# A change to a kernel

A Trainium2 kernel in raw Bass. Each change is traced through the code before it is run; then its result is given, and at the end why.

## The inputs

From the reference program:

~~~python
kernel_name = 'mk_flamingo_gated_d1_seqx_r4_dd8f09'
~~~

The reference program's inputs, by name, type and shape:

~~~text
x: float32 [8, 256, 256]
ctx_1024: float32 [8, 120, 256]
g_xattn: float32 [1]
g_ffn: float32 [1]
L0_xattn_Wq: float32 [256, 16, 16]
L0_xattn_Wk: float32 [256, 4, 16]
L0_xattn_Wv: float32 [256, 4, 16]
L0_xattn_Wo: float32 [16, 256]
L0_ffn_gate_w: float32 [8, 256]
L0_ffn_gate_up_proj: float32 [8, 2048, 256]
L0_ffn_down_proj: float32 [8, 256, 1024]
~~~

## The kernel

This version passes the check below. Parts that the changes do not touch are left out, as marked.

~~~python
from contextlib import ExitStack
import numpy as np
import concourse.bass as bass
from concourse import mybir
F32 = mybir.dt.float32
F32R = mybir.dt.float32r
BF16 = mybir.dt.bfloat16
I32 = mybir.dt.int32
U32 = mybir.dt.uint32
ALU = mybir.AluOpType
ACT = mybir.ActivationFunctionType
AX = mybir.AxisListType
P = 128
B, S, D = 8, 256, 256
A = 120
KVH, GROUPS, HD = 4, 4, 16
E, I = 8, 1024
T = B * S
NT = T // P
TB = S // P
KC = D // P
HR = 2 * HD
EPS = 1e-5
LEAD = 2
NBLK = (2 * T + LEAD * P + E * (P - 1)) // P
NCOL = NBLK + 5
# ... lines 27 to 32 left out
RING = 4
# ... lines 34 to 38 left out
SLOTS = E * CAP // P
BEGINS = SLOTS + 2
META = E
XW = D + E + 2
RSTD, SHIFT = E, E + 1
KEEP = 16
SETS = ((0, 1), (2, 3), (4, 5), (6,), (7,))
KEYS = ((0, 1), (1, 4), (4, 8))
SET_OF = {b: g for g, s in enumerate(SETS) for b in s}
ENDS = {s[-1]: g for g, s in enumerate(SETS)}
NS = len(SETS)
LEAD_SET = 1
assert E * (P - 1) + LEAD * P < CAP and FULL % 2 == 0 and LEAD == 2
PAIR = KVH // 2
RANK_AT = KVH * A
QUAD = P // KVH
assert HD + E <= QUAD and A < P
# ... lines 56 to 68 stand in the diff
        at += n
    return at
NCONST = _const_columns()
NKV = 2 * KC * P + KC * KVH * HD + KC * E + 2
NWQ = KC * GROUPS * P
def build_program(nc, x_d, xT_d, ctx_d, kvw_d, wq_d, wo_d, woT_d, gu_d, dn_d, const_d, out_d):
    rows_d = nc.dram_tensor("rows_scratch", (T + P, XW), F32, kind="Internal").ap()
    ctx = ExitStack()
    with ctx:
        def sb(name, shape, dt=F32):
            return ctx.enter_context(nc.sbuf_tensor(name, shape, dt))
        def sem(name):
            return ctx.enter_context(nc.semaphore(name))
# ... lines 82 to 92 left out
        area = sb("area", [P, KC * B * A])
# ... lines 94 to 100 left out
        mv2 = sb("mv2", [P, NT, 2])
# ... lines 102 to 131 left out
        token_lead = sb("token_lead", [P, LEAD], I32)
# ... lines 133 to 137 left out
        slot, place = slot_f[:, 0, :, :], slot_f[:, 1, :, :]
        value = sb("value", [P, NT, 2])
        token_at = sb("token_at", [P, SLOTS], I32)
        index_in = sb("index_in", [P, RING], I32)
        index_out = sb("index_out", [P, RING + 1], I32)
        ends_f = sb("ends_f", [P, E])
        nblk = sb("nblk", [P, E])
# ... lines 145 to 159 stand in the diff
        early = gu[:, 1, :, :].rearrange("p q n -> p (q n)").bitcast(F32)
        kbd = early[:, 0:B * PAIR * A].rearrange("p (b h a) -> p b h a", b=B, h=PAIR)
        krot = early[:, B * PAIR * A:B * (PAIR + 1) * A].rearrange("p (b a) -> p b a", b=B)
# ... lines 163 to 165 left out
        at = probs_at + 2 * TB * KVH * A
        probsT = early[0:A, at:at + KVH * S].rearrange("p (h s) -> p h s", h=KVH)
        assert at + KVH * S <= 2 * GU
        hits = dn[:, 1, :, :].rearrange("p q n -> p (q n)")
        at = DEPTH * PICKS * (BEGINS)
# ... lines 171 to 180 stand in the diff
        at += 2 * XW
        meta = late[:, at:at + KEEP * META]
        at += KEEP * META
        xs = late[:, at:at + D]
# ... lines 185 to 196 left out
        misc = ctx.enter_context(nc.psum_tensor("misc", [P, 512], F32))
        qbank = ctx.enter_context(nc.psum_tensor("qbank", [P, 512], F32))
        sc = ctx.enter_context(nc.psum_tensor("sc", [P, TB, 512], F32))
        pT = ctx.enter_context(nc.psum_tensor("pT", [P, TB, 512], F32))
        att = ctx.enter_context(nc.psum_tensor("att", [P, TB, 512], F32))
        bank = [misc[:, :], qbank[:, :]] + [sc[:, i, :] for i in range(TB)] + [pT[:, i, :] for i in range(TB)] + [att[:, i, :] for i in range(TB)]
        o_ps, rden_ps = misc[:, 0:S], misc[:, S:2 * S]
        def score_ps(j, hh):
# ... lines 205 to 210 stand in the diff
            a, b = CONSTS[name]
            return const[0:n, a:b]
        ident = c("ident")
        const_in, masks_in, wkv_in, wq_in, wo_in, woT_in = (
            sem(n) for n in ("const_in", "masks_in", "wkv_in", "wq_in", "wo_in", "woT_in"))
        ctx_in = [sem(f"ctx_in{g}") for g in range(3)]
        xT_in = [sem(f"xT_in{g}") for g in range(4)]
        x_in = [sem(f"x_in{b}") for b in range(B)]
        dve_step, pool_step, fills = sem("dve_step"), sem("pool_step"), sem("fills")
        wq_summed, col_psum, wq_ready, gc_ready, wog_psum, wo_ready, tanh_ready = (
            sem(n) for n in ("wq_summed", "col_psum", "wq_ready", "gc_ready", "wog_psum", "wo_ready", "tanh_ready"))
        spread_ready, rden_psum, rden_copied = sem("spread_ready"), sem("rden_psum"), sem("rden_copied")
        k_psum, krot_ready, kbd_ready, v_psum, v_ready = (sem(n) for n in ("k_psum", "krot_ready", "kbd_ready", "v_psum", "v_ready"))
        moments1, moments2, rs_ready, rstd2_ready = (
            sem(n) for n in ("moments1", "moments2", "rs_ready", "rstd2_ready"))
        q_psum, qrot_ready, s_psum, shift_ready, exp_done = (
            sem(n) for n in ("q_psum", "qrot_ready", "s_psum", "shift_ready", "exp_done"))
        pT_psum, pT_copied, o_psum, oT_ready, att_psum, top_done, x2_ready = (
            sem(n) for n in ("pT_psum", "pT_copied", "o_psum", "oT_ready", "att_psum",
                             "top_done", "x2_ready"))
        chosen_ready, rank_psum, slot_ready, value_ready, gap_ready, odds_ready, row_ready = (
            sem(n) for n in ("chosen_ready", "rank_psum", "slot_ready", "value_ready", "gap_ready", "odds_ready",
                             "row_ready"))
# ... lines 234 to 244 stand in the diff
        weights_kept, index_kept, index_settled, y_added, y_free = (
            sem(n) for n in ("weights_kept", "index_kept", "index_settled", "y_added", "y_free"))
        den_made, weight_made = sem("den_made"), sem("weight_made")
        x_staged, xT_made, xT_hi, xT_split = (sem(n) for n in ("x_staged", "xT_made", "xT_hi", "xT_split"))
        gu_made, silu_made, h_made, hT_made, hT_hi, hT_split, y_made, y_out = (
            sem(n) for n in ("gu_made", "silu_made", "h_made", "hT_made", "hT_hi", "hT_split", "y_made", "y_out"))
        block = ctx.enter_context(nc.Block())
        def x_bank(s):
            return bank[4] if isinstance(s, int) and s == 0 else bank[7]
# ... lines 254 to 265 left out
        def tiles_of(g):
            return TB * SETS[g][0], TB * (SETS[g][-1] + 1)
        x_v = x_d[0:T, :].rearrange("(t p) d -> p t d", p=P)
        SPAN = 2 * S
# ... lines 270 to 326 left out
        def _(pool):
# ... lines 328 to 338 left out
            def split_low(e, p):
                pool.wait_ge(w_hi, 3 * e + (p + 1))
                where = e & 1
                nc.gpsimd.tensor_tensor(piece_of(where, 1, p), wraw[:, p * PIECE:(p + 1) * PIECE],
                                        piece_of(where, 0, p), ALU.subtract).then_inc(w_lo, 1)
# ... lines 344 to 348 left out
            n_step = [0]
            def power(var, b, n, out, sig):
                tmp = vareps[:, n_step[0] % 4, 0:TB * n]
                n_step[0] += 1
                nc.gpsimd.tensor_scalar(tmp, var[:, TB * b:TB * (b + n), 1], EPS, None, ALU.add).then_inc(pool_step, 1)
                pool.wait_ge(pool_step, n_step[0])
                nc.gpsimd.tensor_tensor(out, tmp, expo[:, 0:1].broadcast_to([P, TB * n]), ALU.pow).then_inc(sig, n)
# ... lines 356 to 358 left out
            def second_norm(g):
                a, n = SETS[g][0], len(SETS[g])
                pool.wait_ge(moments2, TB * (a + n))
                rstd = x[:, TB * a:TB * (a + n), D + RSTD]
                power(mv2, a, n, rstd, rstd2_ready)
                pool.wait_ge(rstd2_ready, 2 * a + n)
                tmp = mean_rstd[:, g % 2, 0:TB * n]
                n_step[0] += 1
                nc.gpsimd.tensor_tensor(tmp, mv2[:, TB * a:TB * (a + n), 0], rstd, ALU.mult).then_inc(pool_step, 1)
# ... lines 368 to 378 stand in the diff
                                        ALU.mult).then_inc(pool_step, 1)
                pool.wait_ge(pool_step, n_step[0])
                nc.gpsimd.tensor_tensor(x[:, a:z, D:D + E], wpart[:, 0:n, 0, :], wpart[:, 0:n, 1, :], ALU.add)\
                  .then_inc(row_ready, 1)
            def place_values(g):
                a, z = tiles_of(g)
                pool.wait_ge(slot_ready, g + 1)
                nc.gpsimd.tensor_tensor(
# ... lines 387 to 396 stand in the diff
                ins.then_inc(hits_ready, 1)
            def column(s):
                return pool.value_load(tab[0:1, 4, bass.ds(s, 1)], min_val=0, max_val=SLOTS - 1)
            def keep_index(into, s, i):
                nc.gpsimd.tensor_copy(into[:, i:i + 1], token_at[:, bass.ds(column(s), 1)]).then_inc(index_kept, 1)
            def gather(s, q, index, ready=T):
                if not isinstance(s, int) or s >= 2:
                    pool.wait_ge(x_staged, s - 1)
# ... lines 405 to 411 stand in the diff
                pool.wait_ge(lead_rows_out, 16 * (LEAD_SET + 1))
                for s in range(LEAD):
                    gather(s, s % 2, token_lead[:, s:s + 1], ready=S * (SETS[LEAD_SET][-1] + 1))
            score_scale(0, 1)
            score_scale(1, 1)
            score_scale(2, 2)
            pool.wait_ge(masks_in, 16)
            split_low_first(0)
# ... lines 420 to 433 stand in the diff
                if t == 4:
# ... lines 435 to 442 stand in the diff
                nc.gpsimd.indirect_dma_start(
                    out=out_d, out_offset=bass.IndirectOffsetOnAxis(ap=index, axis=0),
                    in_=y[:, r, :], in_offset=None, compute_op=ALU.add).then_inc(y_added, 16)
# ... lines 446 to 449 left out
            def end_pieces(s):
                v = pool.value_load(tab[0:1, 2, bass.ds(s, 1)], min_val=0, max_val=CODES)
                with pool.If(v > 0):
# ... lines 453 to 478 stand in the diff
                scatter(s - 1, r, index_out[:, r:r + 1])
                gather(s + 4, here % 2, index_in[:, here:here + 1])
# ... lines 481 to 496 stand in the diff
            def steps_while_used(s, r, n):
                used = pool.value_load(tab[0:1, 3, bass.ds(s, 1)], min_val=0, max_val=1)
                with pool.If(used > 0):
# ... lines 500 to 514 left out
        def _(act):
# ... lines 516 to 526 left out
            def split_high(e, p):
                act.wait_ge(w_in[p], (e + 1) * 16)
                where = e & 1
                nc.scalar.activation(piece_of(where, 0, p), wraw[:, p * PIECE:(p + 1) * PIECE],
                                     ACT.Copy).then_inc(w_hi, 1)
# ... lines 532 to 558 left out
            def place_keys(g):
# ... lines 560 to 562 left out
                for hh in range(KVH):
                    rows = slice(HR * hh, HR * (hh + 1))
                    ins = nc.scalar.activation(kbd[rows, b0:b1, hh % PAIR, :], krot[rows, b0:b1, :], ACT.Copy)
                ins.then_inc(kbd_ready, 1)
            def second_odds(g):
                act.wait_ge(gap_ready, g + 1)
                act.wait_ge(rstd2_ready, 2 * SETS[g][0] + len(SETS[g]))
                for t in range(TB * SETS[g][0], TB * (SETS[g][-1] + 1)):
                    ins = nc.scalar.activation(odds[:, t, :], gaps[:, t, :], ACT.Exp, scale=x[:, t, D + RSTD:D + RSTD + 1])
                ins.then_inc(odds_ready, 1)
            def stage(s, q):
                act.wait_ge(x_loaded[q], 16 * ((s >> 1) + 1))
                nc.scalar.activation(xs[:, :], xg[:, q, 0:D], ACT.Identity, scale=xg[:, q, D + RSTD:D + RSTD + 1],
                                     bias=xg[:, q, D + SHIFT:D + SHIFT + 1]).then_inc(x_staged, 1)
                nc.scalar.activation(meta[:, bass.ds((s & (KEEP - 1)) * META, META)], xg[:, q, D:D + META], ACT.Copy)\
                  .then_inc(weights_kept, 1)
            def x_high(s, par):
                act.wait_ge(xT_made, s + 1)
                nc.scalar.activation(xT[:, par, 0, :, :].rearrange("p c t -> p (c t)"), x_bank(s)[:, 0:D],
                                     ACT.Copy).then_inc(xT_hi, 1)
            place_keys(0)
            exponentials(0, 0)
            exponentials(0, 1)
            copy_v(1, 0, B, pT[0:A, 1, 0:B * KVH * HD])
            place_keys(1)
# ... lines 588 to 608 stand in the diff
                    act.wait_ge(h_made, 2 * s + hf - 1)
                nc.scalar.activation(silu[:, hf, :], bank[2 * hf][:, :], ACT.Silu).then_inc(silu_made, 1)
            def h_high(s, hf):
                act.wait_ge(hT_made, 2 * s + hf + 1)
                nc.scalar.activation(hT[:, hf, 0, :], bank[4 + hf][:, :], ACT.Copy).then_inc(hT_hi, 1)
# ... lines 614 to 625 left out
            def step(s, par):
                gate(s, 0)
                h_high(s - 1, 1)
                x_high(s + 1, 1 - par)
                stage(s + 2, par)
                middle_piece(s)
# ... lines 632 to 639 stand in the diff
            h_high(0, 0)
# ... lines 641 to 650 stand in the diff
            act.wait_ge(tables_ready, 1)
            with act.Fori(0, PAIRS) as i:
                step(i * 2 + LEAD, 0)
# ... lines 654 to 669 left out
        def _(pe):
            wka_v, wkb_v, wv_v, gw_v = (w.rearrange("p (c n) -> p c n", c=KC) for w in (wka, wkb, wv, gw))
            def project_keys(g, to_a, to_b):
# ... lines 673 to 676 left out
                for to, w in ((to_a, wka_v), (to_b, wkb_v)):
                    for k in range(KC):
                        mm = nc.tensor.matmul(to[:, 0:z - a], w[:, k, :], ctxT[:, k, a:z],
                                              start=(k == 0), stop=(k == KC - 1))
                mm.then_inc(k_psum, 1)
            def project_values(b0, b1, to):
                for b in range(b0, b1):
                    for k in range(KC):
                        mm = nc.tensor.matmul(to[:, (b - b0) * 64:(b - b0 + 1) * 64], ctxT[:, k, b * A:(b + 1) * A],
# ... lines 686 to 734 left out
            def attend(b, j):
# ... lines 736 to 741 left out
                mm = nc.tensor.matmul(att[:, j, 0:D + E], oT[:, P * j:P * (j + 1)], wo[:, :], start=True, stop=True)
                if j == TB - 1:
                    mm.then_inc(att_psum, 1)
            def ranks(g):
# ... lines 746 to 765 left out
                for t in range(a, z):
                    later = a + wide - (t + 1)
                    if later:
                        nc.tensor.matmul(rank_ps[:, t + 1 - a:wide, :].rearrange("p t e -> p (t e)"), ones_bf[:, :],
                                         chosen[:, t:t + 1, :].broadcast_to([P, later, E]), start=False, stop=False)
# ... lines 771 to 791 stand in the diff
            project_keys(0, att[:, 0, :], att[:, 1, :])
            for k in range(KC):
                nc.tensor.matmul(misc[:, P:P + E], ones[:, :], gw_v[:, k, :], start=(k == 0), stop=(k == KC - 1))
            pe.wait_ge(wq_summed, 1)
            for k in range(KC):
                mm = nc.tensor.matmul(misc[:, 0:P], ones[:, :], wq[:, k, :], start=(k == 0), stop=(k == KC - 1))
            mm.then_inc(col_psum, 1)
# ... lines 799 to 802 left out
            for k in range(KC):
                mm = nc.tensor.matmul(misc[:, WOG_AT:WOG_AT + E], woT[:, k, :], gc[:, k, :],
# ... lines 805 to 812 left out
            for t in range(B + 1):
# ... lines 814 to 836 left out
                    for j in range(TB):
                        attend(t - 1, j)
                if t < B:
# ... lines 840 to 846 stand in the diff
                if not isinstance(s, int) or s >= 1:
# ... lines 848 to 853 stand in the diff
                        for n, col in ((0, hf * HALF), (1, I + hf * HALF)):
                            mm = nc.tensor.matmul(bank[2 * hf + n][:, :], xT[:, par, xp, k, :],
                                                  gu_part(where, wp, k * 2 * I + col, HALF),
                                                  start=(k == 0 and xp == 0 and wp == 0), stop=(k == KC - 1 and xp == 1))
                mm.then_inc(gu_made, 1)
            def transpose_h(s, hf):
                pe.wait_ge(h_made, 2 * s + hf + 1)
                if not isinstance(s, int) or s >= 1:
                    pe.wait_ge(hT_split, 2 * s + hf - 1)
                for j in range(JH):
                    mm = nc.tensor.transpose(bank[4 + hf][:, j * P:(j + 1) * P], h[:, hf, j * P:(j + 1) * P], ident)
                mm.then_inc(hT_made, 1)
            def contract(s, hf, e):
# ... lines 867 to 870 left out
                for j in range(JH):
                    for hp, wp in ((0, 0), (0, 1), (1, 0)):
                        mm = nc.tensor.matmul(bank[6][:, 0:D], hT[:, hf, hp, j * P:(j + 1) * P],
# ... lines 874 to 876 left out
                if hf == 1:
                    mm.then_inc(y_made, 1)
            def expert_of(s):
                return pe.value_load(tab[0:1, 0, bass.ds(s, 1)], min_val=0, max_val=E - 1)
            def step(s, par):
# ... lines 882 to 884 left out
                transpose_h(s - 1, 1)
                contract(s - 1, 0, e_before)
                transpose_x(s + 1)
# ... lines 888 to 918 stand in the diff
            def steps_while_used(i, u):
                s = i * 4 + (FULL + u)
                used = pe.value_load(tab[0:1, 3, bass.ds(s, 1)], min_val=0, max_val=1)
# ... lines 922 to 933 left out
        def _(dve):
            V = nc.vector
            n_step = [0]
            def link(ins):
                n_step[0] += 1
                ins.then_inc(dve_step, 1)
                dve.wait_ge(dve_step, n_step[0])
# ... lines 941 to 947 left out
            def first_moments(b):
                dve.wait_ge(x_in[b], 16)
                moments(b, stats, mv, moments1)
# ... lines 951 to 1020 left out
            def add_residual(b):
                rows = x[:, TB * b:TB * b + TB, 0:D]
                V.tensor_tensor(rows, att[:, :, 0:D], rows, ALU.add).then_inc(x2_ready, 1)
            def second_moments(b):
                dve.wait_ge(x2_ready, b + 1)
                moments(b, stats2, mv2, moments2)
# ... lines 1027 to 1030 left out
            def ranks_of_picks(g):
                a, z = tiles_of(g)
                n = z - a
                dve.wait_ge(rank_psum, g + 1)
                link(V.tensor_tensor(prod[:, 0:n, :, :], pick[:, a:z, :, :],
                                     rank_ps[:, 0:n, :].rearrange("p t (o e) -> p t o e", o=1).broadcast_to([P, n, 2, E]),
                                     ALU.mult))
# ... lines 1038 to 1040 left out
            def slots(g):
                a, z = tiles_of(g)
                n = z - a
                whole = lambda ap, i: ap[:, i, a:z, :].rearrange("p t k -> p (t k)")
                with nc.allow_low_precision(reason="whole numbers below 2 ** 24"):
                    link(V.tensor_reduce(whole(slot_i, 0), prod[:, 0:n, :, :].rearrange("p t k e -> p (t k) e"),
                                         AX.X, ALU.add))
                link(V.tensor_scalar(whole(slot_i, 1), whole(slot_i, 0), P - 1, None, ALU.bitwise_and))
                V.tensor_copy(slot_f[:, :, a:z, :], slot_i[:, :, a:z, :]).then_inc(slot_ready, 1)
            def mark_slots(b):
                dve.wait_ge(slot_ready, SET_OF[b] + 1)
                if b >= DEPTH:
                    dve.wait_ge(inverted, b - DEPTH + 1)
                V.tensor_tensor(upto[:, b % DEPTH, :, :],
# ... lines 1055 to 1068 stand in the diff
                    link(V.tensor_copy(from_begin, inv_ps))
                else:
                    link(V.tensor_tensor(from_begin, inv_ps, from_begin, ALU.add))
            def find_tokens():
                add_places(NS - 1)
                V.scalar_tensor_tensor(out=token_at[:, :], in0=from_begin[:, 0:SLOTS], scalar=c("filler"),
                                       in1=from_begin[:, 1:SLOTS + 1], op0=ALU.add, op1=ALU.subtract).then_inc(token_at_ready, 1)
            def x_low(s, par):
                dve.wait_ge(xT_hi, s + 1)
                V.tensor_tensor(xT[:, par, 1, :, :].rearrange("p c t -> p (c t)"), x_bank(s)[:, 0:D],
                                xT[:, par, 0, :, :].rearrange("p c t -> p (c t)"), ALU.subtract).then_inc(xT_split, 1)
# ... lines 1080 to 1149 left out
            for t in range(B + 1):
                ranked = ENDS.get(t - 2)
# ... lines 1152 to 1163 left out
                if t == 0:
                    rope_keys(2)
                    first_moments(2)
                    first_moments(3)
                    dve.wait_ge(masks_in, 16)
                    link(V.tensor_copy(before_bf[:, :], c("before")))
# ... lines 1170 to 1180 stand in the diff
                        add_places(ENDS[t - 4])
                        if ENDS[t - 4] == LEAD_SET:
                            V.scalar_tensor_tensor(out=token_lead[:, :], in0=from_begin[:, 0:LEAD], scalar=c("filler"),
                                                   in1=from_begin[:, 1:LEAD + 1], op0=ALU.add, op1=ALU.subtract)\
                             .then_inc(lead_ready, 1)
                    if t == B:
                        logit_gap(NS - 1)
# ... lines 1188 to 1257 stand in the diff
                h_low(s - 1, 1)
                x_low(s + 1, 1 - par)
                product(s, 1)
# ... lines 1261 to 1277 left out
def shape_constants():
    out = np.zeros((P, NCONST), np.float32)
    def put(name, value):
        a, b = CONSTS[name]
        out[:, a:b] = value
# ... lines 1283 to 1285 left out
    row = np.arange(P) % HR
# ... lines 1287 to 1291 left out
    put("ksin", sign * sin[:A, d // 2].T)
    put("before", np.arange(P)[:, None] < np.arange(P)[None, :])
    put("prio", E - np.arange(E)[None, :])
# ... lines 1295 to 1302 stand in the diff
    put("filler", np.arange(P)[:, None])
    e = np.arange(E)
    leads = e <= E - 2
# ... lines 1306 to 1309 left out
def kernel(**inputs):
# ... lines 1311 to 1332 left out
    rows = np.zeros((T + P, XW), np.float32)
# ... lines 1334 to 1354 left out
~~~

## The check

Each version is built for the chip and then run in the instruction-level simulator with its race detector on. The run must end, and the outputs must be finite and agree with the reference within bounds. A version can fail by a data race, a semaphore race, a deadlock, NaN or inf, wrong values, a read of memory that it has not written, or a refusal by the build. The simulator fills memory that was never written with NaN and refuses most reads of bytes that still belong to an earlier tile. The race detector takes semaphore waits and drains, with what follows from them, as order. Queue order serves between TensorE's matmuls and transposes, except in the row-tile case below; on another engine it does not order a compute instruction's write after an earlier compute instruction's read, whatever the distance. It also counts as data races, when nothing orders them, two engines on one PSUM bank and 32-partition quadrant, reads included; two matmuls from different row tiles of one tiling mode into one bank and quadrant; and two Pool instructions in which different Q7 cores both read or both write the same 16 partitions, the cores being counted from each operand's start partition. A wait on an engine's compute instruction covers its earlier compute instructions. Most reads of SBUF or PSUM bytes last written under another tensor's name are refused, padding included.

## Change 1, to the kernel above

~~~diff
--- before.py
+++ after.py
@@ -56,13 +56,12 @@
 INV_AT = D + E
 PICKS = 2 * TB
 DEPTH = 4
-BY_POOL = 2
 WOG_AT = 160
 CONSTS = {}
 def _const_columns():
     at = 0
     for name, n in (("ident", P), ("kcos", A), ("ksin", A), ("rope", S), ("before", P), ("prio", E),
-                    ("base", E), ("limits", E * NT), ("earlier", E * E), ("blocks", NCOL),
+                    ("base", E), ("limits", E * NT), ("upto_it", E * E), ("row", 1), ("row_above", 1),
                     ("first", E), ("alone", E), ("second", E), ("place", P), ("begin", BEGINS), ("token", NT),
                     ("filler", 1)):
         CONSTS[name] = (at, at + n)
@@ -145,15 +144,14 @@
         startblk = sb("startblk", [P, E])
         endblk = sb("endblk", [P, E])
         skip = sb("skip", [P, E])
-        piece_at = sb("piece_at", [P, 2, E])
-        piece_code = sb("piece_code", [P, 2, E])
-        tabf = sb("tabf", [P, 4, NCOL])
+        code_first = sb("code_first", [P, E])
+        code_second = sb("code_second", [P, E])
+        by_row = sb("by_row", [P, 4, E])
+        row_sum = sb("row_sum", [P, 4])
+        tab_rows = sb("tab_rows", [P, 5])
         tab = sb("tab", [P, 5, NCOL], I32)
         last_block = sb("last_block", [P, 1], I32)
         count_area = area[:, 0:E * NT]
-        by_block = area[:, E * NT:E * NT + NCOL * E].rearrange("p (s e) -> p s e", e=E)
-        by_base = area[:, E * NT + NCOL * E:E * NT + 2 * NCOL * E].rearrange("p (s e) -> p s e", e=E)
-        by_piece = area[:, E * NT + 2 * NCOL * E:E * NT + 4 * NCOL * E].rearrange("p (n s e) -> p n s e", n=2, e=E)
         wraw = sb("wraw", [P, GU + DN])
         gu = sb("gu", [P, 2, 2, GU], F32R)
         dn = sb("dn", [P, 2, 2, DN], F32R)
@@ -171,10 +169,9 @@
         upto = hits[:, 0:at].rearrange("p (q i n) -> p q i n", q=DEPTH, i=PICKS)
         places = [hits[:, at + q * PICKS * P:at + (q + 1) * PICKS * P] for q in range(DEPTH - 1)]
         assert at + (DEPTH - 1) * PICKS * P <= 2 * DN
-        at = E * NT + 2 * NCOL * E
-        at += 2 * NCOL * E
+        at = E * NT
         from_begin = area[:, at:at + BEGINS]
-        assert at + BEGINS <= KC * B * A and PICKS * P <= 2 * NCOL * E
+        assert at + BEGINS <= KC * B * A
         late = xT_all[:, :, :].rearrange("p k n -> p (k n)")
         at = 0
         xg = late[:, at:at + 2 * XW].rearrange("p (q n) -> p q n", q=2)
@@ -205,6 +202,7 @@
             at = (PAIR * j + hh % PAIR) * A
             return sc[:, hh // PAIR, at:at + A]
         inv_ps = att[:, 0, INV_AT:INV_AT + BEGINS]
+        tab_ps = misc[0:1, 0:5 * NCOL]
         count_ps = sc[:, 1, RANK_AT:RANK_AT + E]
         rank_ps = sc[:, 0, RANK_AT:RANK_AT + 4 * E].rearrange("p (t e) -> p t e", e=E)
         def c(name, n=P):
@@ -234,11 +232,11 @@
         hits_ready, last_hits, upto_ready, inverted, token_at_ready, rows_out, rows_filler, out_init, zero_out = (
             sem(n) for n in ("hits_ready", "last_hits", "upto_ready", "inverted", "token_at_ready", "rows_out", "rows_filler",
                              "out_init", "zero_out"))
-        bases_ready, experts_ready, tables_ready, all_landed = (
-            sem(n) for n in ("bases_ready", "experts_ready", "tables_ready", "all_landed"))
+        rows_tabled, tab_psum, tables_ready, all_landed = (
+            sem(n) for n in ("rows_tabled", "tab_psum", "tables_ready", "all_landed"))
+        loads_ended = sem("loads_ended")
         hole_ready, lead_ready, lead_rows_out, ends_read, lead_expert_set = (
             sem(n) for n in ("hole_ready", "lead_ready", "lead_rows_out", "ends_read", "lead_expert_set"))
-        loads_ended = sem("loads_ended")
         w_in = [sem(f"w_in{p}") for p in range(3)]
         w_hi, w_lo, w_lo_first = sem("w_hi"), sem("w_lo"), sem("w_lo_first")
         x_loaded = [sem(f"x_loaded{p}") for p in range(2)]
@@ -368,11 +366,18 @@
                 pool.wait_ge(pool_step, n_step[0])
                 nc.gpsimd.tensor_scalar(x[:, TB * a:TB * (a + n), D + SHIFT], tmp, -1.0, None, ALU.mult)\
                   .then_inc(rstd2_ready, n)
+            def rstd_alone(g):
+                a, n = SETS[g][0], len(SETS[g])
+                pool.wait_ge(moments2, TB * (a + n))
+                pool.wait_ge(rstd2_ready, 2 * a)
+                power(mv2, a, n, x[:, TB * a:TB * (a + n), D + RSTD], rstd2_ready)
             def share_out(g):
                 a, z = tiles_of(g)
                 n = z - a
                 pool.wait_ge(chosen_ready, g + 1)
                 pool.wait_ge(odds_ready, g + 1)
+                if g >= 1:
+                    pool.wait_ge(row_ready, g)
                 n_step[0] += 1
                 nc.gpsimd.tensor_tensor(wpart[:, 0:n, :, :], pick[:, a:z, :, :],
                                         odds[:, a:z, :].rearrange("p t (k o) -> p t k o", o=1).broadcast_to([P, n, 2, E]),
@@ -387,10 +392,10 @@
                     value[:, a:z, :], c("token")[:, a:z].rearrange("p (t o) -> p t o", o=1).broadcast_to([P, z - a, 2]),
                     place[:, a:z, :], ALU.subtract).then_inc(value_ready, 1)
                 pool.wait_ge(value_ready, g + 1)
-            def mark_places(b, n):
+            def mark_places(b):
                 if b >= DEPTH:
                     pool.wait_ge(inverted, b - DEPTH + 1)
-                for i in range(n):
+                for i in range(PICKS):
                     t, k = TB * b + i // 2, i % 2
                     ins = nc.gpsimd.tensor_scalar(at_place[b % DEPTH][:, i, :], c("place"), place[:, t, k:k + 1],
                                                   value[:, t, k:k + 1], ALU.is_equal, ALU.mult)
@@ -405,7 +410,7 @@
                     pool.wait_ge(weights_kept, s - 1)
                 pool.sem_inc(index_settled, 1)
                 nc.gpsimd.indirect_dma_start(out=xg[:, q, :], out_offset=None, in_=rows_d[0:P + ready, :],
-                                             in_offset=bass.IndirectOffsetOnAxis(ap=index, axis=0))                  .then_inc(x_loaded[q], 16)
+                                             in_offset=bass.IndirectOffsetOnAxis(ap=index, axis=0)).then_inc(x_loaded[q], 16)
             def gather_lead():
                 pool.wait_ge(lead_ready, 1)
                 pool.wait_ge(rows_filler, 16)
@@ -420,14 +425,23 @@
             for t in range(1, B + 1):
                 if t in (2, 4):
                     score_scale(t + 2, 2)
-                if t - 2 in ENDS:
-                    share_out(ENDS[t - 2])
+                if t == B:
+                    place_values(NS - 2)
+                    share_out(NS - 2)
+                    rstd_alone(NS - 1)
+                elif t == B - 1:
+                    place_values(NS - 3)
+                    gather_lead()
+                    mark_places(B - 4)
+                    rstd_alone(NS - 2)
+                    mark_places(B - 3)
+                    share_out(NS - 3)
+                elif t - 2 in ENDS:
                     place_values(ENDS[t - 2])
                     for b in SETS[ENDS[t - 2]]:
-                        mark_places(b, PICKS)
-                        if b == 4:
-                            gather_lead()
-                if t - 1 in ENDS:
+                        mark_places(b)
+                    share_out(ENDS[t - 2])
+                if t - 1 in ENDS and t < B - 1:
                     second_norm(ENDS[t - 1])
                 if t in (1, 4):
                     split_low_first(1 if t == 1 else 2)
@@ -435,8 +449,6 @@
                     pool.wait_ge(w_lo_first, 3 * (PIECE // CHUNK))
                     pool.sem_inc(w_lo, 3)
             share_out(NS - 1)
-            place_values(NS - 1)
-            mark_places(B - 1, BY_POOL)
             def scatter(n, r, index):
                 pool.wait_ge(y_out, n + 1)
                 pool.sem_inc(index_settled, 1)
@@ -453,26 +465,8 @@
                     for p in range(3):
                         with pool.If((v & (1 << p)) > 0):
                             split_low((v >> 3) + 1, p)
-            nc.gpsimd.tensor_copy(index_out[:, 0:1], token_lead[:, 0:1]).then_inc(index_kept, 1)
-            pool.wait_ge(token_at_ready, 1)
-            pool.wait_ge(rows_out, 16 * (NS - 1 - LEAD_SET))
-            pool.wait_ge(bases_ready, 1)
-            for s in range(LEAD, RING):
-                keep_index(index_in, s, s)
-            pool.wait_ge(index_kept, 3)
-            for s in range(LEAD, RING):
-                gather(s, s % 2, index_in[:, s:s + 1])
-            split_low(1, 0)
-            keep_index(index_in, RING, 0)
-            pool.wait_ge(index_kept, 4)
-            gather(RING, 0, index_in[:, 0:1])
-            keep_index(index_in, RING + 1, 1)
-            pool.wait_ge(zero_out, 16)
-            pool.wait_ge(out_init, 16 * B)
             def step(s, r, lead=False):
-                if lead:
-                    split_low(1, 1)
-                else:
+                if not lead:
                     middle_piece(s)
                 pool.wait_ge(index_kept, s * 2 + 3)
                 here, ahead = (r + 1) % RING, (r + 2) % RING
@@ -481,16 +475,30 @@
                 keep_index(index_out, s, here)
                 keep_index(index_in, s + 5, ahead)
                 if lead:
+                    split_low(1, 1)
                     split_low(1, 2)
                 else:
                     end_pieces(s)
                 pool.wait_ge(y_added, 16 * s)
                 pool.sem_inc(y_free, 1)
+            nc.gpsimd.tensor_copy(index_out[:, 0:1], token_lead[:, 0:1]).then_inc(index_kept, 1)
+            pool.wait_ge(rows_out, 16 * (NS - 1 - LEAD_SET))
+            pool.wait_ge(tables_ready, 1)
+            for s in range(LEAD, RING):
+                keep_index(index_in, s, s)
+            pool.wait_ge(index_kept, 3)
+            for s in range(LEAD, RING):
+                gather(s, s % 2, index_in[:, s:s + 1])
+            keep_index(index_in, RING, 0)
+            pool.wait_ge(index_kept, 4)
+            gather(RING, 0, index_in[:, 0:1])
+            keep_index(index_in, RING + 1, 1)
+            split_low(1, 0)
+            pool.wait_ge(zero_out, 16)
+            pool.wait_ge(out_init, 16 * B)
             SURE = (FULL - 1) // RING
             for u in range(RING):
                 step(u + 1, u, lead=(u + 1 < LEAD))
-                if u + 1 < LEAD:
-                    pool.wait_ge(tables_ready, 1)
             with pool.Fori(1, SURE) as i:
                 for u in range(RING):
                     step(i * RING + (u + 1), u)
@@ -588,21 +596,23 @@
             for t in range(B + 1):
                 if t < B:
                     copy_pT(t, 0)
-                if t == B:
-                    stage(0, 0)
-                    x_high(0, 0)
-                if t - 2 in ENDS:
-                    second_odds(ENDS[t - 2])
                 if t < B:
                     copy_pT(t, 1)
                     copy_shares(t)
                 if t + 1 < B:
                     exponentials(t + 1, 0)
                     exponentials(t + 1, 1)
+                if t == B:
+                    stage(0, 0)
+                    x_high(0, 0)
+                    stage(1, 1)
+                if t - 2 in ENDS:
+                    second_odds(ENDS[t - 2])
                 if t == 0:
                     place_keys(2)
                 if t < 3:
                     split_high(0, t)
+            second_odds(NS - 1)
             def gate(s, hf):
                 act.wait_ge(gu_made, 2 * s + hf + 1)
                 if not isinstance(s, int) or s >= 1:
@@ -632,8 +642,6 @@
                 gate(s, 1)
                 h_high(s, 0)
                 end_pieces(s)
-            stage(1, 1)
-            second_odds(NS - 1)
             gate(0, 0)
             x_high(1, 1)
             gate(0, 1)
@@ -641,10 +649,10 @@
             split_high(1, 0)
             gate(1, 0)
             h_high(0, 1)
+            split_high(1, 1)
             stage(2, 0)
             x_high(2, 0)
             stage(3, 1)
-            split_high(1, 1)
             gate(1, 1)
             h_high(1, 0)
             split_high(1, 2)
@@ -771,21 +779,15 @@
                 nc.tensor.matmul(out, before_bf[:, :], chosen[:, a:a + wide, :].rearrange("p t e -> p (t e)"),
                                  start=False, stop=True).then_inc(rank_psum, 1)
             def invert(b, first, last):
-                pe.wait_ge(hits_ready, b + 1)
-                if b == B - 1:
-                    pe.wait_ge(last_hits, 1)
+                if b >= B - 2:
+                    pe.wait_ge(last_hits, b - (B - 3))
+                else:
+                    pe.wait_ge(hits_ready, b + 1)
                 pe.wait_ge(upto_ready, b + 1)
                 for i in range(PICKS):
                     mm = nc.tensor.matmul(inv_ps, at_place[b % DEPTH][:, i, :], upto[:, b % DEPTH, i, :],
                                           start=(b == first and i == 0), stop=(b == last and i == PICKS - 1))
                 mm.then_inc(inverted, 1)
-            def transpose_x(s):
-                pe.wait_ge(x_staged, s + 1)
-                if not isinstance(s, int) or s >= 1:
-                    pe.wait_ge(xT_split, s)
-                for k in range(KC):
-                    mm = nc.tensor.transpose(x_bank(s)[:, k * P:(k + 1) * P], xs[:, k * P:(k + 1) * P], ident)
-                mm.then_inc(xT_made, 1)
             pe.wait_ge(fills, 4)
             warm_up(12)
             pe.wait_ge(wkv_in, 16)
@@ -840,7 +842,14 @@
                     mix_values(t)
                 if t in (1, 3):
                     project_q((t + 1) // 2 + 1)
-            def expand(s, par, hf, e):
+            def transpose_x(s):
+                pe.wait_ge(x_staged, s + 1)
+                if not isinstance(s, int) or s >= 1:
+                    pe.wait_ge(xT_split, s)
+                for k in range(KC):
+                    mm = nc.tensor.transpose(x_bank(s)[:, k * P:(k + 1) * P], xs[:, k * P:(k + 1) * P], ident)
+                mm.then_inc(xT_made, 1)
+            def expand(s, par, hf, e, between=None):
                 if hf == 0:
                     pe.wait_ge(xT_hi, s + 1)
                     pe.wait_ge(w_lo, (e + 1) * 3)
@@ -848,6 +857,8 @@
                     pe.wait_ge(h_made, 2 * s + hf - 1)
                 where = e & 1
                 for k in range(KC):
+                    if k == 1 and between is not None:
+                        between()
                     for xp, wp in ((0, 0), (0, 1), (1, 0)):
                         if hf == 0 and k == 0 and xp == 1:
                             pe.wait_ge(xT_split, s + 1)
@@ -888,31 +899,38 @@
                 expand(s, par, 1, e)
                 transpose_h(s, 0)
                 contract(s - 1, 1, e_before)
+            def last_ranks():
+                ranks(NS - 1)
+            def turn_tables():
+                pe.wait_ge(rows_tabled, 1)
+                for k in range(5):
+                    mm = nc.tensor.matmul(tab_ps[:, k * NCOL:(k + 1) * NCOL], tab_rows[:, k:k + 1], ident[:, 0:NCOL],
+                                          start=True, stop=True)
+                mm.then_inc(tab_psum, 1)
             late = SETS[NS - 3][0]
             pe.wait_ge(lead_expert_set, 1)
             e = pe.value_load(lead_expert[0:1, 0:1], min_val=0, max_val=E - 1)
             pe.wait_ge(pT_copied, TB * B)
             transpose_x(0)
-            expand(0, 0, 0, e)
+            expand(0, 0, 0, e, between=last_ranks)
             pe.wait_ge(x2_ready, B)
             for b in SETS[NS - 3]:
                 invert(b, late, B - 1)
-            ranks(NS - 1)
             pe.wait_ge(ends_read, 1)
             expand(0, 0, 1, e)
-            transpose_x(1)
             invert(B - 2, late, B - 1)
             invert(B - 1, late, B - 1)
+            transpose_x(1)
             transpose_h(0, 0)
             expand(1, 1, 0, e)
             transpose_h(0, 1)
-            pe.wait_ge(token_at_ready, 1)
+            turn_tables()
             contract(0, 0, e)
-            transpose_x(2)
             expand(1, 1, 1, e)
             transpose_h(1, 0)
             contract(0, 1, e)
-            pe.wait_ge(experts_ready, 1)
+            transpose_x(2)
+            pe.wait_ge(tables_ready, 1)
             with pe.Fori(0, PAIRS) as i:
                 step(i * 2 + LEAD, 0)
                 step(i * 2 + (LEAD + 1), 1)
@@ -1055,14 +1073,25 @@
                                 c("begin").rearrange("p (o n) -> p o n", o=1).broadcast_to([P, PICKS, BEGINS]),
                                 slot[:, TB * b:TB * (b + 1), :].rearrange("p t (k o) -> p (t k) o", o=1)
                                 .broadcast_to([P, PICKS, BEGINS]), ALU.is_le).then_inc(upto_ready, 1)
-            def mark_last_places():
-                b = B - 1
-                dve.wait_ge(value_ready, NS)
-                for i in range(BY_POOL, PICKS):
+            def value_of_last():
+                a, z = tiles_of(NS - 1)
+                dve.wait_ge(slot_ready, NS)
+                link(V.tensor_tensor(
+                    value[:, a:z, :], c("token")[:, a:z].rearrange("p (t o) -> p t o", o=1).broadcast_to([P, z - a, 2]),
+                    place[:, a:z, :], ALU.subtract))
+            def mark_places(b):
+                dve.wait_ge(inverted, b - DEPTH + 1)
+                for i in range(PICKS):
                     t, k = TB * b + i // 2, i % 2
                     ins = V.tensor_scalar(at_place[b % DEPTH][:, i, :], c("place"), place[:, t, k:k + 1],
                                           value[:, t, k:k + 1], ALU.is_equal, ALU.mult)
                 ins.then_inc(last_hits, 1)
+            def shift_rows(g):
+                a, n = SETS[g][0], len(SETS[g])
+                rows = slice(TB * a, TB * (a + n))
+                dve.wait_ge(rstd2_ready, 2 * a + n)
+                V.scalar_tensor_tensor(out=x[:, rows, D + SHIFT], in0=mv2[:, rows, 0], scalar=-1.0,
+                                       in1=x[:, rows, D + RSTD], op0=ALU.mult, op1=ALU.mult).then_inc(rstd2_ready, n)
             def add_places(g):
                 dve.wait_ge(inverted, SETS[g][-1] + 1)
                 if g == 0:
@@ -1170,11 +1199,6 @@
                     link(V.tensor_copy(base_bf[:, 0, :], c("base")))
                     link(V.memset(chosen[:, NT:NT + 1, :], 0.0))
                     link(V.memset(hole_bf[:, :, :], 0.0))
-                elif t + 3 < B:
-                    first_moments(t + 3)
-                if ranked is not None:
-                    for b in SETS[ranked]:
-                        mark_slots(b)
                 if t >= 1:
                     best_two(t - 1)
                     if t < B and t - 4 in ENDS:
@@ -1188,70 +1212,79 @@
                     add_residual(t - 1)
                 if t == B:
                     x_low(0, 0)
-                    second_moments(t - 1)
                 if t < B:
                     normalise_o(t)
                 if t - 1 in ENDS:
                     choose(ENDS[t - 1])
                     if t < B:
                         logit_gap(ENDS[t - 1])
-                if 1 <= t < B:
+                if t == B:
+                    shift_rows(NS - 2)
+                    ranks_of_picks(NS - 1)
+                    V.tensor_copy(ends_f[:, :], rank_ps[:, TB, :]).then_inc(ends_read, 1)
+                    slots(NS - 1)
+                    value_of_last()
+                elif ranked is not None:
+                    for b in SETS[ranked]:
+                        mark_slots(b)
+                if t >= 1:
                     second_moments(t - 1)
-            ranks_of_picks(NS - 1)
-            V.tensor_copy(ends_f[:, :], rank_ps[:, TB, :]).then_inc(ends_read, 1)
-            slots(NS - 1)
+                    if t + 3 < B:
+                        first_moments(t + 3)
+            mark_slots(B - 2)
+            dve.wait_ge(value_ready, NS - 1)
+            mark_places(B - 2)
+            shift_rows(NS - 1)
+            mark_places(B - 1)
             mark_slots(B - 1)
-            mark_last_places()
             product(0, 0)
-            x_low(1, 1)
             dve.wait_ge(ends_read, 1)
             cmp_ = count_area.rearrange("p (e n) -> p e n", e=E)
             link(V.tensor_tensor(cmp_, ends_f[:, :].rearrange("p (e o) -> p e o", o=1).broadcast_to([P, E, NT]),
                                  c("limits").rearrange("p (e n) -> p e n", e=E), ALU.is_gt))
             link(V.tensor_reduce(nblk[:, :], cmp_, AX.X, ALU.add))
             cum = count_area[:, 0:E * E].rearrange("p (e n) -> p e n", e=E)
-            link(V.tensor_tensor(cum, c("earlier").rearrange("p (e n) -> p e n", e=E),
+            link(V.tensor_tensor(cum, c("upto_it").rearrange("p (e n) -> p e n", e=E),
                                  nblk[:, :].rearrange("p (o e) -> p o e", o=1).broadcast_to([P, E, E]), ALU.mult))
-            link(V.tensor_reduce(startblk[:, :], cum, AX.X, ALU.add))
-            all_blocks = c("blocks").rearrange("p (s o) -> p s o", o=1).broadcast_to([P, NCOL, E])
-            for_blocks = lambda ap: ap.rearrange("p (o e) -> p o e", o=1).broadcast_to([P, NCOL, E])
-            link(V.tensor_tensor(endblk[:, :], startblk[:, :], nblk[:, :], ALU.add))
+            link(V.tensor_reduce(endblk[:, :], cum, AX.X, ALU.add))
             link(V.tensor_scalar(skip[:, :], nblk[:, :], -1.0, float(CAP // P), ALU.mult, ALU.add))
-            link(V.memset(skip[:, E - 1:E], 0.0))
+            x_low(1, 1)
+            find_tokens()
             product(0, 1)
-            find_tokens()
-            link(V.tensor_tensor(by_block, for_blocks(endblk[:, :]), all_blocks, ALU.is_le))
-            link(V.tensor_tensor(by_base, by_block, for_blocks(skip[:, :]), ALU.mult))
-            link(V.tensor_reduce(tabf[:, 3, :], by_base, AX.X, ALU.add))
-            link(V.tensor_tensor(tabf[:, 3, :], tabf[:, 3, :], c("blocks"), ALU.add))
-            link(V.tensor_scalar(tabf[:, 0, :], c("blocks"), endblk[:, E - 1:E], None, ALU.is_lt))
-            V.tensor_tensor(tab[:, 4, :], tabf[:, 3, :], tabf[:, 0, :], ALU.mult).then_inc(bases_ready, 1)
+            def aside(ins):
+                n_step[0] += 1
+                ins.then_inc(dve_step, 1)
+            aside(V.tensor_scalar(by_row[:, 0, :], endblk[:, :], c("row"), None, ALU.is_le))
+            aside(V.scalar_tensor_tensor(out=by_row[:, 1, :], in0=endblk[:, :], scalar=c("row"), in1=skip[:, :],
+                                         op0=ALU.is_le, op1=ALU.mult))
+            aside(V.tensor_tensor(startblk[:, :], endblk[:, :], nblk[:, :], ALU.subtract))
+            aside(V.scalar_tensor_tensor(out=code_second[:, :], in0=nblk[:, :], scalar=1.0, in1=c("second"),
+                                         op0=ALU.is_gt, op1=ALU.mult))
+            link(V.scalar_tensor_tensor(out=code_first[:, :], in0=nblk[:, :], scalar=1.0, in1=c("alone"),
+                                        op0=ALU.is_equal, op1=ALU.mult))
+            aside(V.tensor_scalar(tab_rows[:, 3:4], endblk[:, E - 1:E], c("row"), None, ALU.is_gt))
+            aside(V.scalar_tensor_tensor(out=by_row[:, 3, :], in0=startblk[:, :], scalar=c("row_above"), in1=code_second[:, :],
+                                         op0=ALU.is_equal, op1=ALU.mult))
+            link(V.tensor_tensor(code_first[:, :], code_first[:, :], c("first"), ALU.add))
+            link(V.scalar_tensor_tensor(out=by_row[:, 2, :], in0=startblk[:, :], scalar=c("row"), in1=code_first[:, :],
+                                        op0=ALU.is_equal, op1=ALU.mult))
+            link(V.tensor_reduce(row_sum[:, :], by_row[:, :, :], AX.X, ALU.add))
+            aside(V.tensor_scalar(tab_rows[:, 0:1], row_sum[:, 0:1], float(E - 1), None, ALU.min))
+            aside(V.scalar_tensor_tensor(out=tab_rows[:, 4:5], in0=row_sum[:, 1:2], scalar=c("row"), in1=tab_rows[:, 3:4],
+                                         op0=ALU.add, op1=ALU.mult))
+            aside(V.tensor_copy(tab_rows[:, 1:2], row_sum[:, 3:4]))
+            aside(V.tensor_scalar(last_block[:, :], endblk[:, E - 1:E], -1.0, None, ALU.add))
+            link(V.tensor_tensor(tab_rows[:, 2:3], row_sum[:, 2:3], row_sum[:, 3:4], ALU.add))
+            dve.sem_inc(rows_tabled, 1)
             h_low(0, 0)
-            link(V.tensor_copy(tab[:, 3, :], tabf[:, 0, :]))
-            link(V.tensor_reduce(tabf[:, 0, :], by_block, AX.X, ALU.add))
-            link(V.tensor_scalar(tab[:, 0, :], tabf[:, 0, :], float(E - 1), None, ALU.min))
-            V.tensor_scalar(last_block[:, :], endblk[:, E - 1:E], -1.0, None, ALU.add).then_inc(experts_ready, 1)
+            dve.wait_ge(tab_psum, 1)
+            V.tensor_copy(tab[0:1, :, :], tab_ps.rearrange("o (k s) -> o k s", k=5)).then_inc(tables_ready, 1)
             product(1, 0)
             h_low(0, 1)
             x_low(2, 0)
-            link(V.tensor_copy(piece_at[:, 0, :], startblk[:, :]))
-            link(V.tensor_scalar(piece_at[:, 1, :], nblk[:, :], 1.0, -float(NCOL), ALU.is_equal, ALU.mult))
-            link(V.scalar_tensor_tensor(out=piece_at[:, 1, :], in0=piece_at[:, 1, :], scalar=1.0,
-                                        in1=startblk[:, :], op0=ALU.add, op1=ALU.add))
-            link(V.scalar_tensor_tensor(out=piece_code[:, 0, :], in0=nblk[:, :], scalar=1.0, in1=c("alone"),
-                                        op0=ALU.is_equal, op1=ALU.mult))
-            link(V.tensor_tensor(piece_code[:, 0, :], piece_code[:, 0, :], c("first"), ALU.add))
-            link(V.tensor_copy(piece_code[:, 1, :], c("second")))
-            for n in range(2):
-                link(V.tensor_tensor(by_piece[:, n, :, :], for_blocks(piece_at[:, n, :]), all_blocks, ALU.is_equal))
-                link(V.tensor_tensor(by_piece[:, n, :, :], by_piece[:, n, :, :], for_blocks(piece_code[:, n, :]),
-                                     ALU.mult))
-            link(V.tensor_reduce(tabf[:, 1:3, :].rearrange("p n s -> p (n s)"),
-                                 by_piece.rearrange("p n s e -> p (n s) e"), AX.X, ALU.add))
-            link(V.tensor_copy(tab[:, 1, :], tabf[:, 2, :]))
-            V.tensor_tensor(tab[:, 2, :], tabf[:, 1, :], tabf[:, 2, :], ALU.add).then_inc(tables_ready, 1)
             product(1, 1)
             h_low(1, 0)
+            dve.wait_ge(tables_ready, 1)
             weigh(0)
             def step(s, par):
                 product(s, 0)
@@ -1295,8 +1328,9 @@
     put("base", np.arange(E)[None, :] * (CAP // P))
     steps = np.where(np.arange(NT) == 0, -1, P * np.arange(NT))
     put("limits", (np.arange(E)[:, None] * CAP + steps[None, :]).reshape(1, -1))
-    put("earlier", (np.arange(E)[None, :] < np.arange(E)[:, None]).reshape(1, E * E))
-    put("blocks", np.arange(NCOL)[None, :])
+    put("upto_it", (np.arange(E)[None, :] <= np.arange(E)[:, None]).reshape(1, E * E))
+    put("row", np.arange(P)[:, None])
+    put("row_above", np.arange(P)[:, None] - 1)
     put("place", np.arange(P)[None, :])
     put("begin", P * np.arange(BEGINS)[None, :])
     put("token", P * np.arange(NT)[None, :] + np.arange(P)[:, None] + P)
~~~

### Trace

1. Hunks in order.
- Constants: `earlier` and `blocks` become `upto_it`, `row` and `row_above`; `BY_POOL` goes.
- SBUF: `piece_at`, `piece_code` and `tabf` go; `code_first`, `code_second`, `by_row`, `row_sum` and `tab_rows` come. `from_begin` moves down inside `area`.
- PSUM: new `tab_ps = misc[0:1, 0:5 * NCOL]`.
- Semaphores: `bases_ready` and `experts_ready` go; `rows_tabled` and `tab_psum` come.
- Pool: `rstd_alone`, a `row_ready` wait in `share_out`, reordered marking, gathers gated by `tables_ready`.
- ACT: `stage(1, 1)`, `second_odds` and `split_high(1, 1)` move.
- PE: `invert` waits on `last_hits` for b = 6, 7; `last_ranks` runs inside `expand(0,0,0)`; `turn_tables` is added; `transpose_x(1)` and `transpose_x(2)` move.
- DVE: places of b = 6, 7, `shift_rows`, table arithmetic by row with `aside`, and a copy of `tab_ps` into `tab`.

2. Sizes. T = 2048, so NBLK = (4096 + 256 + 1016) // 128 = 41 and NCOL = 46. `tab_ps` is 5 * 46 = 230 columns, inside one bank of 512. Each matmul has a [128,1] stationary operand and `ident[:, 0:46]` moving, giving out[0, s] = tab_rows[s, k]. Both operands are fp32 in SBUF, the output is fp32 in PSUM at partition 0. Shapes are legal, and the five matmuls write disjoint columns with nothing accumulating.

3. Does dropping `memset(skip[:, E-1:E], 0.0)` change row 4 of the table? For e = 7 the term counts only when endblk[7] <= row. Then `tab_rows[:, 3:4]` (endblk[7] > row) is 0, and the product is 0. For a used row the term is 0. Values agree.

4. Does the second-piece code differ? Before, nblk == 1 moved the position out by NCOL; now `code_second` is (nblk > 1) * second at startblk == row - 1. They would differ for nblk == 0, but `limits` has step -1 at n = 0, so each expert counts at least one block. `endblk` is the inclusive prefix sum by `<=`, and `startblk` = endblk - nblk. The tables match.

5. Are the `aside` results visible? The Trainium skill's Vector page warns that the DRAIN does not make a same-engine read after write safe. `startblk` and `code_second` are asides; the next `link` on `code_first` waits for the full `dve_step` count, covering both before `by_row[:, 3, :]` reads them. `tab_rows[:, 3:4]` and `by_row` 3 are covered by the two following links, before the reduce. The final link covers all `tab_rows` columns before `dve.sem_inc(rows_tabled, 1)`. This chain holds.

6. Pool and DVE at the end of the token phase. ENDS is {1:0, 3:1, 5:2, 6:3, 7:4}. Pool at t = 7 does `place_values(2)`, `gather_lead`, `mark_places(4)`, `rstd_alone(3)`, `mark_places(5)`, `share_out(2)`; at t = 8 `place_values(3)`, `share_out(3)`, `rstd_alone(4)`. `hits_ready` thus ends at 6, enough for `invert(5)`. `last_hits` reaches 1 and 2 for b = 6 and 7, matching b - 5. `rstd_alone(4)` waits `rstd2_ready` >= 14: Pool brings it to 13, `shift_rows(3)` waits 13 and adds 1. Then 15 and 16. The increments of the two engines alternate under waits, so no wait is met by the wrong one. `gather_lead` needs `lead_ready`, from DVE at t = 7 after `inverted` >= 4, which depends on marks of Pool's t = 5. No cycle appears.

7. ACT's earlier `stage(1, 1)` overwrites `xs`. Could `transpose_x(0)` still read it? `x_high(0, 0)` just before waits `xT_made` >= 1, the increment of that transpose. It is ordered.

8. `last_ranks` inside `expand(0,0,0)`: `rank_ps` lies in sc[:, 0], bank 2, while the expansion accumulates in banks 0 and 1. Its `start` flags clear only their own bank, so the open groups in banks 0 and 1 survive.

9. Which bank does `turn_tables` write, and who holds it? `bank = [misc[:, :], qbank[:, :]] + ...` makes `misc` bank[0]. PE issues `expand(1, 1, 0, e)`, `transpose_h(0, 1)`, `turn_tables()`. The expansion with hf = 0 writes `bank[2 * hf + n]`, thus bank[0] and bank[1], full 512 columns, and raises `gu_made` to 3. The reader of bank[0] is ACT's `gate(1, 0)`: it waits `gu_made` >= 3 and runs `Silu` over `bank[2 * hf][:, :]`. So the table matmuls overwrite partition 0, columns 0 to 229, of block 1's gate sums.

10. Does a wait put `gate(1, 0)` before `turn_tables`? `transpose_h(0, 1)` waits `h_made` >= 2, the result of `product(0, 1)`, which needs `gate(0, 1)` (`silu_made` 2), not the third. Its `hT_split` wait is skipped for s = 0. `turn_tables` waits only `rows_tabled`. Before that increment DVE runs `x_low(1, 1)` (needs `xT_hi` 2, from `x_high(1, 1)`), `find_tokens` (needs `inverted` 8) and `product(0, 1)`. On ACT the order is `gate(0, 0)`, `x_high(1, 1)`, `gate(0, 1)`, `h_high(0, 0)`, `split_high(1, 0)`, `gate(1, 0)`. DVE's own `h_low(0, 0)` and `product(1, 0)` come after `rows_tabled`. Nothing carries the third `silu_made` to PE before the write. The body of `product` is left out, but `product(0, 1)` has no use for block 1's gate, and DVE waiting on it there would not follow from any printed line.

11. Consequence of 10: a TensorE write and a ScalarE read touch the same bytes of one PSUM bank and quadrant, unordered. The skill's PSUM page says such pairs are a collision and are not arbitrated. If PE is first, row 0 of the gate is also wrong; the detector needs only the missing order.

12. The rest of the table path. DVE copies `tab_ps` after `tab_psum` and raises `tables_ready`; PE waits `tables_ready` before the loop's next `expand` on bank 0. Pool reads `tab` and `token_at` after `tables_ready`, which is later on DVE than `find_tokens`. The copy's side is sound; only the write's side lacks order.

13. Weighing. No build refusal and no wait cycle was found, and the values of the tables are right. The fault is the missing order between `gate(1, 0)` and the `turn_tables` matmuls on `misc`; it exists on every schedule, while wrong values depend on timing. The forecast is a data race on PSUM bank 0 between PE and ACT.

Verdict before the run: it fails with a data race (chance of passing: 6 in 100).

### Result

The version failed with a data race.

~~~text
PsumBankConflict: PSUM bank conflict (core 0): PE WRITE(misc) and the earlier Activation READ(misc) both use PSUM bank 0, partitions 0-31, and nothing orders them: the earlier instruction is Activation instruction #138 and engine PE is only synchronized with Activation instructions through #135.
Prior Instruction I-3150 : ACT Activation wait:S[h_made]>=1 out=[dt.float32@xT_all_set+1940:[[4096, 128], [1, 512]]] in=[dt.float32@misc_set:[[512, 128], [1, 512]], 0, 1, 0] func=ActivationFunctionType.Silu  update:S[silu_made]++1
Current Instruction I-5044 :  PE Matmult wait:S[rows_tabled]>=1 out=[dt.float32@misc_set:[[512, 1], [1, 46]]] in=[dt.float32@const_set:[[1269, 128], [1, 46]], dt.float32@tab_rows_set:[[5, 128], [1, 1]]] start_tensor_calc=True stop_tensor_calc=True tile_size=(128, 32) tile_position=(0, 0) 
~~~

## Trying a fix

Step 9, with step 10, found this fault. Activation instruction #138 is `gate(1, 0)`, the Silu with `h_made` >= 1; PE is ordered only through #135. I-5044 is the first `turn_tables` matmul. PE needs the third `silu_made`, which also orders DVE's later copy of `tab_ps`.

~~~diff
--- before.py
+++ after.py
@@ -904,4 +904,5 @@
             def turn_tables():
                 pe.wait_ge(rows_tabled, 1)
+                pe.wait_ge(silu_made, 3)
                 for k in range(5):
                     mm = nc.tensor.matmul(tab_ps[:, k * NCOL:(k + 1) * NCOL], tab_rows[:, k:k + 1], ident[:, 0:NCOL],
~~~

The third `silu_made` comes from `gate(1, 0)`, so its read of bank 0 precedes all five table matmuls. The gate needs `gu_made` 3 and `h_made` 1, both produced without `tab_psum`, so the wait should close no cycle. `split_high(1, 0)` before it needs a weight load whose issue is left out. The fourth increment needs the expansion that PE issues after the wait. The main risk is a second fault in the moved token and table work, hidden so far. Chance of passing: 77 in 100.

The patched version passed the check.

The run confirms the added order: `pe.wait_ge(silu_made, 3)` puts `gate(1, 0)` before the table matmuls, and through `tab_psum` before DVE's copy, with no deadlock. It cures the fault in the simulator; the patched version was not run on a chip. The wait for the third `silu_made` serves while `tab_ps` stays in `misc`; a bank that no gate reads is another place to mend, given waits of its own.

## Why change 1 failed

The rule that decides the case is that two engines may not use one PSUM bank and 32-partition quadrant without order between them, reads included. It comes from the check and from the Trainium skill's PSUM page. The earlier kernel built the tables on DVE in SBUF, so no such write or copy existed.

The rule also covers DVE's copy of `tab_ps`. It waits for `tab_psum`, which followed the matmuls and so carried no order after the gate's read either.

A chip is exposed too: the page says such overlap raises `PSUM_COLLISION` and spoils reads, and a late `gate(1, 0)` would read table data on partition 0. Not run.

The trace in hindsight. The forecast was right, by the reported cause. Steps 9 and 10 decided it: `misc` is bank[0], and `transpose_h(0, 1)` needs only `h_made` 2.

Step 12 is false where it says "The copy's side is sound" and "only the write's side lacks order". DVE's copy of `tab_ps` also reads bank 0, partition 0, and waits for `tab_psum`; in the failing version no printed wait orders it after `gate(1, 0)`. The run stopped before showing this; in the patched version PE's wait comes before `tab_psum`, so it orders the copy as well.

Step 10 rested on the left-out body of `product`; the message settles that doubt, since PE was synchronized with Activation only through #135.

To carry over. When a change places a small new result in a PSUM bank that a pipeline already uses, list every other engine's last access, read or write, to that bank and 32-partition quadrant before the write, and every access there during the new result's life, and find the wait that orders each; the wait for the new operand alone need not order them.
